# A change to a kernel

A Trainium2 kernel in raw Bass. Each change is traced through the code before it is run; then its result is given, and at the end why.

## The inputs

From the reference program:

~~~python
kernel_name = 'mk_recurrent_d4_jaxref_r4_0c06dc'
~~~

The reference program's inputs, by name, type and shape:

~~~text
L0_attn_x: float32 [8, 512, 256]
L0_attn_W_in: float32 [256, 1024]
L0_attn_conv_w: float32 [512, 1, 4]
L0_attn_conv_b: float32 [512]
L0_attn_W_x: float32 [512, 96]
L0_attn_W_dt: float32 [64, 512]
L0_attn_b_dt: float32 [512]
L0_attn_A_log: float32 [512, 16]
L0_attn_D: float32 [512]
L0_attn_W_out: float32 [512, 256]
L0_ffn_U1: float32 [256, 64]
L0_ffn_V1: float32 [64, 1024]
L0_ffn_b1: float32 [1024]
L0_ffn_U2: float32 [1024, 64]
L0_ffn_V2: float32 [64, 256]
L0_ffn_b2: float32 [256]
L1_attn_Wq_l: float32 [256, 256]
L1_attn_Wk_l: float32 [256, 256]
L1_attn_Wv_l: float32 [256, 256]
L1_attn_Wo_l: float32 [256, 256]
L1_attn_Wq_g: float32 [256, 256]
L1_attn_Wk_g: float32 [256, 256]
L1_attn_Wv_g: float32 [256, 256]
L1_attn_Wo_g: float32 [256, 256]
L1_ffn_Wr: float32 [8, 256]
L1_ffn_We: float32 [8, 256, 256]
L2_attn_w_qkv: float32 [768, 256]
L2_attn_w_out: float32 [256, 256]
L2_ffn_gate_w: float32 [8, 256]
L2_ffn_w1: float32 [8, 256, 1024]
L2_ffn_w2: float32 [8, 1024, 256]
L3_attn_wq: float32 [256, 256]
L3_attn_bq: float32 [256]
L3_attn_wk: float32 [256, 256]
L3_attn_bk: float32 [256]
L3_attn_wv: float32 [256, 256]
L3_attn_bv: float32 [256]
L3_attn_wo: float32 [256, 256]
L3_attn_bo: float32 [256]
L3_ffn_W_r: float32 [256, 256]
L3_ffn_W_k: float32 [256, 256]
L3_ffn_W_v: float32 [256, 256]
L3_ffn_mu_r: float32 [256]
L3_ffn_mu_k: float32 [256]
~~~

## The kernel

This version passes the check below. Parts that the changes do not touch are left out, as marked.

~~~python
import concourse.bass as bass
from concourse import mybir
from contextlib import ExitStack
import math
F32 = mybir.dt.float32
BF16 = mybir.dt.bfloat16
ALU = mybir.AluOpType
ACT = mybir.ActivationFunctionType
AX = mybir.AxisListType
P = 128
NB, T, D = 8, 512, 256
TT = T // P
DT = D // P
LN_EPS = 1e-5
DMA = 16
class Chip:
    def __init__(self, nc, stage, side=None):
        self.nc, self.stage, self.side, self.stack, self.sems = nc, stage, side, ExitStack(), []
# ... lines 19 to 25 left out
    def sb(self, name, shape, dtype=F32):
        return self.stack.enter_context(self.nc.sbuf_tensor(f"{self.stage}_{name}", list(shape), dtype, side=self.side))
    def psum(self):
        return self.stack.enter_context(self.nc.psum_tensor(f"{self.stage}_psum", [P, 8, 512], F32))
    def sem(self, name):
        self.sems.append(self.nc.alloc_semaphore(f"{self.stage}_{name}"))
        return self.sems[-1]
# ... lines 33 to 41 left out
def wait_past(eng, sem, count):
    if not isinstance(count, int) or count > 0:
        eng.wait_ge(sem, count)
# ... lines 45 to 56 left out
    def step(instruction):
        instruction.then_inc(sem, 1)
        count[0] += 1
        eng.wait_ge(sem, count[0])
# ... lines 61 to 68 left out
class LayerNorm:
# ... lines 70 to 75 left out
        self.xn = c.sb("xn", [P, TT, D])
        self.eps_set, self.stats_ready, self.begun, self.var_ready, self.std_ready, self.rstd_ready, self.ready = (
            c.sem(f"ln_{n}") for n in ("eps_set", "stats_ready", "begun", "var_ready", "std_ready", "rstd_ready", "xn"))
    def dve_setup(self, dve):
        dve.memset(self.eps[:, :], LN_EPS).then_inc(self.eps_set, 1)
# ... lines 81 to 92 stand in the diff
        for i in range(TT):
            dve.tensor_scalar(self.xn[:, i], x[:, i], self.moments[:, i, 0:1], self.rstd[:, i:i + 1],
                              ALU.subtract, ALU.mult).then_inc(self.ready, 1)
    def act(self, act, b):
# ... lines 97 to 113 left out
class Turned:
    def __init__(self, c, ps, ident, pairs):
        self.ps, self.ident, self.pairs = ps, ident, pairs
        self.done, self.copied = c.sem("turn_done"), c.sem("turn_copied")
    def pe(self, pe):
        for n, (src, _) in enumerate(self.pairs):
            if n >= 4:
                pe.wait_ge(self.copied, n - 3)
            pe.transpose(self.ps[:, n % 4, 0:P], src, self.ident[:, :]).then_inc(self.done, 1)
        pe.wait_ge(self.copied, len(self.pairs))
    def act(self, act):
        for n, (_, dst) in enumerate(self.pairs):
            act.wait_ge(self.done, n + 1)
            act.copy(dst, self.ps[:, n % 4, 0:P]).then_inc(self.copied, 1)
# ... lines 128 to 133 left out
class Split:
    TILES = 2 * DT
    STORES = TILES * NPART
    def __init__(self, c, q_parts, k_parts):
# ... lines 138 to 140 left out
        self.parts = c.sb("parts", [P, self.TILES, NPART, T], BF16)
        self.copied, self.high, self.rest_ready, self.middle, self.ready, self.stored = (
            c.sem(f"split_{n}") for n in ("copied", "high", "rest", "middle", "ready", "stored"))
# ... lines 144 to 153 left out
    def act(self, act, b, n, bank, **how):
        act.wait_ge(self.rest_ready, b * self.TILES + n + 1)
        act.activation(self.full[:, n], bank, ACT.Identity, **how).then_inc(self.copied, 1)
    def act_middle(self, act, b):
        for n in range(self.TILES):
            act.wait_ge(self.rest_ready, b * self.TILES + n + 1 + self.TILES)
            act.copy(self.parts[:, n, 1], self.rest[:, n]).then_inc(self.middle, 1)
    def dve(self, dve, b, n):
        dve.wait_ge(self.copied, b * self.TILES + n + 1 + self.TILES)
        if n == 0:
            dve.wait_ge(self.stored, (b + 1) * self.STORES * DMA)
        dve.tensor_copy(self.parts[:, n, 0], self.full[:, n]).then_inc(self.high, 1)
        dve.wait_ge(self.high, b * self.TILES + n + 1)
        dve.wait_ge(self.ready, b * self.TILES + n + 1)
        dve.tensor_tensor(self.rest[:, n], self.full[:, n], self.parts[:, n, 0], ALU.subtract).then_inc(self.rest_ready, 1)
    def pool(self, pool, b, n):
        pool.wait_ge(self.middle, b * self.TILES + n + 1)
        pool.tensor_tensor(self.parts[:, n, 2], self.rest[:, n], self.parts[:, n, 1], ALU.subtract).then_inc(self.ready, 1)
    def sp(self, sp, b, n):
# ... lines 173 to 175 left out
        for part in range(NPART):
            row = (part if n < DT else NPART - 1 - part) * HD
            dst = to[b, row:row + HD, m * heads * T:(m + 1) * heads * T].rearrange("e (h t) -> h e t", h=heads)
            sp.dma_start(dst, self.parts[:, n, part]).then_inc(self.stored, DMA)
class DirectSplit:
    TILES = 2 * DT
    STORES = TILES * NPART
    def __init__(self, c, q_parts, k_parts, rest=None, slots=1):
        self.q_parts, self.k_parts, self.slots = q_parts, k_parts, slots
        self.rest = c.sb("rest", [P, self.TILES, T]) if rest is None else rest
        self.parts = [c.sb(f"parts{slot}", [P, self.TILES, NPART, T], BF16) for slot in range(slots)]
        self.high, self.rest_ready, self.middle, self.ready = (
            c.sem(f"split_{n}") for n in ("high", "rest", "middle", "ready"))
# ... lines 189 to 194 left out
    def wait_stored(self, eng, b, slot=0):
# ... lines 196 to 198 left out
    def act_high(self, act, b, n, bank, bias=None, slot=0):
        if n == 0:
            self.wait_stored(act, b, slot)
        high = self.parts[slot][:, n, 0]
        if bias is None:
            act.copy(high, bank).then_inc(self.high, 1)
        else:
            act.activation(high, bank, ACT.Identity, bias=bias).then_inc(self.high, 1)
    def act_middle(self, act, b, slot=0):
        for n in range(self.TILES):
            act.wait_ge(self.rest_ready, b * self.TILES + n + 1)
            act.copy(self.parts[slot][:, n, 1], self.rest[:, n]).then_inc(self.middle, 1)
    def dve(self, dve, b, n, bank, bias=None, slot=0):
        dve.wait_ge(self.high, b * self.TILES + n + 1)
        dve.wait_ge(self.ready, b * self.TILES + n + 1)
        high = self.parts[slot][:, n, 0]
        if bias is None:
            dve.tensor_tensor(self.rest[:, n], bank, high, ALU.subtract).then_inc(self.rest_ready, 1)
        else:
            dve.scalar_tensor_tensor(self.rest[:, n], bank, bias, high, ALU.add, ALU.subtract).then_inc(self.rest_ready, 1)
    def pool(self, pool, b, n, slot=0):
        pool.wait_ge(self.middle, b * self.TILES + n + 1)
        pool.tensor_tensor(self.parts[slot][:, n, 2], self.rest[:, n], self.parts[slot][:, n, 1],
                           ALU.subtract).then_inc(self.ready, 1)
    def sp(self, sp, b, n, slot=0):
# ... lines 224 to 226 left out
        for part in range(NPART):
            row = (part if n < DT else NPART - 1 - part) * HD
            dst = to[b, row:row + HD, m * heads * T:(m + 1) * heads * T].rearrange("e (h t) -> h e t", h=heads)
            sp.dma_start(dst, self.parts[slot][:, n, part]).then_inc(self.stored[slot], DMA)
def load_stack(sp, dst, parts, b, g, k_side, loaded):
    row = 0
    for first_q, n, first_k in STACK:
        first = first_k if k_side else first_q
        sp.dma_start(dst[row:row + n * HD], parts[b, first * HD:(first + n) * HD, g * GH * T:(g + 1) * GH * T].rearrange(
# ... lines 236 to 261 left out
class Context:
# ... lines 263 to 267 left out
        self.out_turned, self.inverted, self.scaled_ready, self.ready = (
            c.sem(n) for n in ("out_turned", "den_inverted", "out_scaled", "ctx"))
    def dve_setup(self, dve):
        for sem in (self.out_turned, self.scaled_ready, self.ready):
# ... lines 272 to 274 left out
    def turn(self, dve, n, bank):
        dve.wait_ge(self.scaled_ready, n + 1)
        dve.transpose(self.turned[:, :], bank).then_inc(self.out_turned, 1)
    def scale_by(self, dve, b, g, den_inv):
# ... lines 279 to 286 left out
        dve.tensor_tensor(self.scaled[:, :].rearrange("p (c e) -> p c e", e=QUAD)[:, :, half], blocks[:, :, 0:HD],
                          den_inv.unsqueeze(2).broadcast_to([P, T // QUAD, HD]), ALU.mult).then_inc(self.scaled_ready, 1)
    def scale(self, dve, b, g):
        self.scale_by(dve, b, g, self.den_inv[:, :])
    def scale_in(self, dve, b, g, bank):
        self.scale_by(dve, b, g, bank[:, 0:T // QUAD])
# ... lines 293 to 298 left out
class TwoParts:
    def __init__(self, c, name, shape):
        self.high, self.low = (c.sb(f"{name}_{part}", shape, F32R) for part in ("high", "low"))
        self.rounded, self.ready = c.sem(f"{name}_rounded"), c.sem(f"{name}_parts")
    def take_high(self, dve, x, piece):
        dve.tensor_copy(self.high[piece], x).then_inc(self.rounded, 1)
    def take_low(self, dve, x, piece, count, begun=None):
        dve.wait_ge(self.rounded, count)
        if begun is not None:
            dve.sem_inc(begun, 1)
        dve.tensor_tensor(self.low[piece], x, self.high[piece], ALU.subtract).then_inc(self.ready, 1)
    def both(self, piece):
        return self.high[piece], self.low[piece]
def three_passes(pe, out, left, right, first, final):
    for n, (a, b) in enumerate(((0, 0), (0, 1), (1, 0))):
        last = pe.matmul(out, left[a], right[b], start=(first and n == 0), stop=(final and n == 2))
    return last
DI, DS, TAPS, RANK = 512, 16, 4, 64
MT = DI // P
F0, R0 = 1024, 64
FT0 = F0 // P
def channels_tensor(nc, name):
# ... lines 321 to 323 left out
def skewed(eng, step):
    step(0, None, None, None, 0)
    step(1, 0, None, None, 1)
    step(2, 1, 0, None, 0)
    step(3, 2, 1, 0, 1)
    with eng.Fori(2, NB // 2) as pair:
        b = pair * 2
        step(b, b - 1, b - 2, b - 3, 0)
        step(b + 1, b, b - 1, b - 2, 1)
    step(None, NB - 1, NB - 2, NB - 3, 0)
    step(None, None, NB - 1, NB - 2, 1)
    step(None, None, None, NB - 1, 0)
def stage_mamba_in(nc, w, early, x_in, xc_out, z_out, dt_out, u_out, bc_out, low_out):
# ... lines 337 to 343 stand in the diff
        conv_w = c.sb("conv_w", [P, MT, TAPS])
        conv_b = c.sb("conv_b", [P, MT])
        b_dt = c.sb("b_dt", [P, MT])
# ... lines 347 to 354 stand in the diff
        xc = c.sb("xc", [P, 2, MT, T])
        z = c.sb("z", [P, MT, T])
        low = c.sb("low", [R0, T])
        xp = c.sb("xp", [RANK + 2 * DS, T])
        v = c.sb("v", [P, MT, T])
        expo = c.sb("expo", [P, MT, T])
# ... lines 361 to 374 stand in the diff
        W_LOADS, MADE = 7, 1
        def all_made(eng):
            eng.wait_ge(w_loaded, W_LOADS * DMA)
            eng.wait_ge(ident_made, 2)
            eng.wait_ge(made, MADE)
        def tiles(t):
            return t.rearrange("p (m t) -> p m t", m=MT)
        with nc.Block() as block:
            @block.sync
            def _(sp):
                def load_x(b):
# ... lines 386 to 392 stand in the diff
                    (conv_w[:, :, :], w["conv_w"].rearrange("(m p) a k -> p m (a k)", p=P)),
                ):
                    sp.dma_start(dst, src).then_inc(w_loaded, DMA)
                with nc.allow_non_contiguous_dma(reason="short vectors, once"):
                    for dst, src in ((conv_b, w["conv_b"]), (b_dt, w["b_dt"])):
                        sp.dma_start(dst[:, :], column(src, MT)).then_inc(w_loaded, DMA)
                    early.load_weights(sp)
                def step(first, second, third, fourth, slot, load_next=False):
# ... lines 401 to 417 stand in the diff
                        sp.dma_start(tiles(xc_out[second]), xc[:, 1 - slot]).then_inc(xc_stored, DMA)
                step(0, None, None, None, 0, True)
                step(1, 0, None, None, 1, True)
                step(2, 1, 0, None, 0, True)
                step(3, 2, 1, 0, 1, True)
                step(4, 3, 2, 1, 0, True)
                for stored in (dt_stored, u_stored):
# ... lines 425 to 428 left out
                sp.wait_ge(bc_stored, 4 * DMA)
# ... lines 430 to 437 left out
                step(None, None, NB - 1, NB - 2, 1)
                step(None, None, None, NB - 1, 0)
                for stored in (xc_stored, z_stored, dt_stored, u_stored, bc_stored, low_stored):
                    sp.wait_ge(stored, NB * DMA)
# ... lines 442 to 497 stand in the diff
            def _(dve):
# ... lines 499 to 586 stand in the diff
                            pe.wait_ge(xi_copied, second * MT + MT)
# ... lines 588 to 603 stand in the diff
                            pe.wait_ge(v_ready, third * MT + 3)
                        elif second is not None:
                            pe.wait_ge(xi_copied, second * MT + 3)
                        for k in range(DT):
                            for i in range(TT):
                                last = pe.transpose(ps[:, 1 + k, i * P:(i + 1) * P], xn[:, i, k * P:(k + 1) * P], ident[:, :])
                            last.then_inc(xt_done, 1)
                skewed(pe, step)
STEPS = DS * MT
RING = 4
CHUNK = 4
NCHUNK = DS // CHUNK
# ... lines 616 to 619 left out
Y_BANK, DECAY_BANK = 2, 4
# ... lines 621 to 627 left out
def beside_scan(eng, scan, ffn, finish, prepare):
    def batch(b, slot, before, after):
        for n in range(STEPS):
            if before:
                finish(n, b - 1, 1 - slot)
# ... lines 633 to 639 left out
    for n in range(STEPS):
        finish(n, NB - 1, 1)
def nothing(n, b, slot):
    pass
def on_pool(n):
    return n % DS in POOL_STATES
def pool_products(n):
    m, s = divmod(n, DS)
# ... lines 648 to 650 left out
class LateTiles:
# ... lines 652 to 667 left out
    def load(self, sp, nc, w, x_in):
        sp.dma_start(self.x, token_tiles(x_in, 0)).then_inc(self.x_loaded, DMA)
        for n, name in enumerate(("Wq_l", "Wk_l", "Wv_l")):
# ... lines 671 to 676 left out
class ScanTiles:
    DT_U, XC, Z = (0, 1), (2,), (3,)
    EARLY_CHUNKS = 2
    def __init__(self, c, late, weights, channels_in, bc_in):
        self.weights, self.channels_in, self.bc_in = weights, channels_in, bc_in
        self.ident = c.sb("ident", [P, P])
        self.w_out = c.sb("w_out", [P, MT, D])
        self.v1 = c.sb("v1", [R0, F0])
        self.u2 = c.sb("u2", [P, FT0, R0])
        self.v2b = c.sb("v2b", [R0 + 1, D])
        self.a_neg = c.sb("a_neg", [P, MT, DS])
# ... lines 688 to 696 left out
    def complete(self, c):
        for tiles, n in zip(self.channels, ("dt", "u", "xc", "z")):
            tiles += [c.sb(f"{n}{k}", [P, MT, T]) for k in range(len(tiles), 2)]
        for tiles, n in ((self.b_all, "b"), (self.c_all, "c")):
            tiles += [c.sb(f"{n}_all{k}", [P, CHUNK, T]) for k in range(self.EARLY_CHUNKS, NCHUNK)]
    W_LOADS = 7
    def load_weights(self, sp):
        w = self.weights
# ... lines 705 to 707 left out
        for dst, src in (
# ... lines 709 to 711 left out
            (self.v2b[0:R0, :], w["V2"]),
            (self.v2b[R0:R0 + 1, :], w["b2"].rearrange("(a n) -> a n", a=1)),
# ... lines 714 to 738 left out
def stage_mamba_scan(nc, early, late, w_late, x_in, low_in, x_out):
    with Chip(nc, "mamba") as c:
# ... lines 741 to 743 left out
        dt, u, xc, z = early.channels
# ... lines 745 to 748 left out
        low = c.sb("low", [R0, T])
# ... lines 750 to 753 left out
        ps = c.psum()
# ... lines 755 to 766 left out
        with nc.Block() as block:
# ... lines 768 to 862 left out
            def _(dve):
# ... lines 864 to 876 left out
                def scan(n, b, slot):
# ... lines 878 to 882 left out
                    bank = ps[:, DECAY_BANK + n % RING]
# ... lines 884 to 894 left out
                def finish(n, b, slot):
                    if n == 5:
                        gated(b, slot, MT - 1)
                    if n in GATE_STEPS:
                        j = GATE_STEPS.index(n)
                        half = halves(TT)[j]
                        bank = ps[:, j].rearrange("p (i d) -> p i d", d=D)
# ... lines 902 to 913 left out
            def _(pe):
# ... lines 915 to 952 left out
                def finish(n, b, slot):
                    if PROJ_STEP <= n < PROJ_STEP + 2 * TT:
                        i, half = divmod(n - PROJ_STEP, 2)
                        if half == 0 and i == 0:
                            pe.wait_ge(y_gated, b * MT + MT)
                            pe.wait_ge(gate_ready, b + 1)
                        for m in (2 * half, 2 * half + 1):
                            last = pe.matmul(ps[:, i // 2, i % 2 * D:(i % 2 + 1) * D], z[slot][:, m, i * P:(i + 1) * P],
                                             w_out[:, m], start=(m == 0), stop=(m == MT - 1))
                        if half == 1 and i % 2 == 1:
                            last.then_inc(s_done, 1)
# ... lines 964 to 1002 left out
def stage_chunks(nc, w, late, x_in, xn, q_parts, k_parts, v, gate, chunks, means_out, means):
    with Chip(nc, "chunks_shared") as c:
        tiles = ChunkTiles(c)
        stage_chunks_in(nc, w, late, tiles, x_in, xn, q_parts, k_parts, v, gate)
        stage_chunks_attend(nc, tiles, xn, q_parts, k_parts, v, chunks, means_out, means)
def stage_chunks_in(nc, w, late, attention, x_in, xn_out, q_out, k_out, v_out, gate_out):
    with Chip(nc, "chunks_in") as c:
# ... lines 1010 to 1015 left out
        ln = LayerNorm(c)
        xn = ln.xn
        xn_t = c.sb("xn_t", [P, DT, T])
# ... lines 1019 to 1023 left out
        ps = c.psum()
# ... lines 1025 to 1027 left out
        xn_parts = TwoParts(c, "xn_t", [P, 2, DT, T])
# ... lines 1029 to 1032 left out
        xt_done, xt_copied, qk_done, v_done, v_copied, logits_done = (
            c.sem(n) for n in ("xt_done", "xt_copied", "qk_done", "v_done", "v_copied", "logits_done"))
# ... lines 1035 to 1042 left out
        with nc.Block() as block:
# ... lines 1044 to 1134 left out
            def _(dve):
# ... lines 1136 to 1144 left out
                def take_low(b, slot):
                    for m in range(DT):
                        xn_parts.take_low(dve, xn_t[:, m], (slice(None), slot, m), b * DT + m + 1)
# ... lines 1148 to 1283 left out
def stage_chunks_attend(nc, attention, xn_in, q_in, k_in, v_in, chunks_out, means_out, chunk_means):
    with Chip(nc, "chunks") as c:
# ... lines 1286 to 1297 left out
        ps = c.psum()
# ... lines 1299 to 1327 left out
        with nc.Block() as block:
# ... lines 1329 to 1350 left out
            def _(act):
# ... lines 1352 to 1368 left out
                def finish(b, more):
                    act.wait_ge(chunks_ready, b * 2 + 3)
                    act.dma_start(token_tiles(chunks_out, b), chunks[:, :, :]).then_inc(chunks_stored, DMA)
                    if more:
                        load_xn(act, b + 1)
# ... lines 1374 to 1379 left out
                def step(b, g, first, before, ended, done, rest):
                    if g is not None:
                        for pair in range(PAIRS):
                            exp(b, g, pair)
                        if not (g == NG - 1 and first is None):
                            nxt = (b, g + 1) if g + 1 < NG else (b + 1, 0)
                            shifts(*nxt, range(GH))
                    if rest is not None:
                        finish(rest, g is not None)
                        finish_means(rest)
# ... lines 1390 to 1394 left out
            def _(dve):
# ... lines 1396 to 1416 left out
                def add_xn(b, j):
# ... lines 1418 to 1422 left out
                    tiles = slice(2 * j, 2 * j + 2)
# ... lines 1424 to 1452 left out
            def _(pe):
# ... lines 1454 to 1503 left out
                def project(b, j, shifted):
                    if j == 0:
                        pe.wait_ge(context.ready, b * GP + GP + 1)
                    if shifted:
                        if j == 0:
                            pe.wait_ge(p_ready, (b * NG + NG + 2) * PAIRS + PAIRS)
                        else:
                            pe.wait_ge(max_copied, (b * NG + NG + 2) * GH + 2 * GH)
                    for i in (2 * j, 2 * j + 1):
                        for gp in range(GP):
                            last = pe.matmul(ps[:, PROJ_BANKS[j], i % 2 * D:(i % 2 + 1) * D], context.ctx[:, gp, i * P:(i + 1) * P],
                                             wo[:, gp], start=(gp == 0), stop=(gp == GP - 1))
                    last.then_inc(proj_done, 1)
# ... lines 1517 to 1552 left out
        R = self.ROWS
        self.weights, self.means_in, self.out = weights, means_in, out
# ... lines 1555 to 1582 left out
        step = in_turn(pool, self.made)
# ... lines 1584 to 1593 left out
        R = self.ROWS
# ... lines 1595 to 1603 left out
        R = self.ROWS
# ... lines 1605 to 1613 left out
        R, s, top, den = self.ROWS, self.s, self.top, self.den
# ... lines 1615 to 1638 left out
        R = self.ROWS
# ... lines 1640 to 1646 left out
        for bank, weight in ((1, self.wk), (2, self.wq)):
# ... lines 1648 to 1665 left out
        R = self.ROWS
# ... lines 1667 to 1772 left out
        self.probs_in, self.xn_in, self.weights = probs_in, xn_in, w
# ... lines 1774 to 1816 left out
    def dve(self, dve, n):
        k, op = divmod(n, self.OPS)
        eight = slice(8 * k, 8 * k + 8)
        if n == 0:
            dve.wait_ge(self.probs_loaded, DMA)
        else:
            dve.wait_ge(self.top_step, n)
        if op == 0:
            dve.max(self.best[:, eight], self.work[:, :]).then_inc(self.top_step, 1)
        elif op == 1:
            dve.max_index(self.place[:, eight], self.best[:, eight], self.work[:, :]).then_inc(self.top_step, 1)
        else:
            dve.match_replace(self.work[:, :], self.best[:, eight], self.work[:, :], -1.0).then_inc(self.top_step, 1)
# ... lines 1830 to 1832 left out
def stage_causal(nc, w, means, choice, x_in, chunks, context, gate, x_out, xn, q_parts, k_parts, v, s_out, probs):
    with Chip(nc, "causal_shared") as c:
        tiles = CausalTiles(c)
        stage_causal_in(nc, w, tiles, means, x_in, chunks, context, gate, x_out, xn, q_parts, k_parts, v, probs)
        stage_causal_attend(nc, tiles, choice, q_parts, k_parts, v, s_out)
def stage_causal_in(nc, w, attention, means, x_in, chunks_in, context_in, gate_in, x_out, xn_out, q_out, k_out, v_out, probs_out):
    with Chip(nc, "causal_in") as c:
# ... lines 1840 to 1851 left out
        ln = LayerNorm(c)
        xn = ln.xn
        xn_t = c.sb("xn_t", [P, DT, T])
# ... lines 1855 to 1858 left out
        ps = c.psum()
# ... lines 1860 to 1867 left out
        xt_done, xt_copied, qk_done, v_done, v_copied, gate_done = (
            c.sem(n) for n in ("xt_done", "xt_copied", "qk_done", "v_done", "v_copied", "gate_done"))
# ... lines 1870 to 2086 left out
def stage_causal_attend(nc, attention, choice, q_in, k_in, v_in, s_out):
    with Chip(nc, "causal") as c:
# ... lines 2089 to 2097 left out
        ps = c.psum()
# ... lines 2099 to 2129 left out
        with nc.Block() as block:
# ... lines 2131 to 2151 left out
            def _(act):
# ... lines 2153 to 2168 left out
                def finish(b, j):
                    if j == 0:
                        act.wait_ge(s_stored, b * DMA + DMA)
                    act.wait_ge(proj_done, b * 2 + j + 1)
                    act.copy(so[:, 2 * j:2 * j + 2, :], ps[:, 7].rearrange("p (i n) -> p i n", n=D)).then_inc(proj_copied, 1)
                    if j == 1:
                        act.wait_ge(proj_copied, b * 2 + 3)
                        act.dma_start(token_tiles(s_out, b), so[:, :, :]).then_inc(s_stored, DMA)
                def step(b, g, first, before, ended, done):
                    for kt in range(TT):
                        if g is not None:
                            exp(b, g, kt)
                        if kt < 2 and g is not None and not (g == NG - 1 and first is None):
                            nxt = (b, g + 1) if g + 1 < NG else (b + 1, 0)
                            shifts(*nxt, range(2 * kt, 2 * kt + 2))
                        if done is not None and kt >= 2:
                            finish(done, kt - 2)
# ... lines 2186 to 2246 left out
            def _(pe):
# ... lines 2248 to 2268 left out
                def second_scores(b, g, kt, pair):
# ... lines 2270 to 2273 left out
                    for j in range(2):
                        bank = ps[:, 2 + n % 2 * 2 + j]
# ... lines 2276 to 2289 left out
                def project(b, j, shifted):
                    if j == 0:
                        pe.wait_ge(context.ready, b * GP + GP + 1)
                        if shifted:
                            pe.wait_ge(max_copied, b * NG * GH + (NG + 3) * GH + GH)
                    pe.wait_ge(proj_copied, b * 2 + j + 1)
                    for i in (2 * j, 2 * j + 1):
                        for gp in range(GP):
                            last = pe.matmul(ps[:, 7, i % 2 * D:(i % 2 + 1) * D], context.ctx[:, gp, i * P:(i + 1) * P], wo[:, gp],
                                             start=(gp == 0), stop=(gp == GP - 1))
                    last.then_inc(proj_done, 1)
# ... lines 2301 to 2323 left out
        ps = c.psum()
# ... lines 2325 to 2327 left out
def experts_gather(nc, choice, ps, prob_t, place_t, slots):
    with Chip(nc, "gather") as c:
        ident, token, best, place_f, place_all, xn, in_loaded = (
            choice.ident, choice.token, choice.best, choice.place_f, choice.place_all, choice.xn, choice.in_loaded)
        xn_parts = TwoParts(c, "xn", [P, 2, TT, D])
        picks = c.sb("picks", [P, 2, TT, NE2 * TOP2], F32R)
        turn_done, turn_copied = c.sem("turn_done"), c.sem("turn_copied")
        ready, done, copied, copy_begun = (c.sem(n) for n in ("ready", "done", "copied", "copy_begun"))
# ... lines 2336 to 2510 left out
def experts_scatter(nc, distance, x_in, s_in, x_out, ps, tokens, place_t, slots):
    with Chip(nc, "scatter") as c:
# ... lines 2513 to 2518 left out
        ready, begun, done, gate_ready, gated, added = (
            c.sem(n) for n in ("ready", "begun", "done", "gate_ready", "gated", "added"))
        with nc.Block() as block:
# ... lines 2522 to 2540 left out
            def _(pool):
                pool.sem_inc(added, 4)
                with pool.Fori(0, NB // 2) as i:
                    for r in range(2):
                        for j in range(2):
                            tiles = slice(2 * j, 2 * j + 2)
# ... lines 2547 to 2550 left out
                        for j in range(2):
                            tiles = slice(2 * j, 2 * j + 2)
# ... lines 2553 to 2602 left out
def stage_distance(nc, w, weights, x_in, q_parts, k_parts, q2, k2, v, gate, x_out):
    with Chip(nc, "distance_shared") as c:
        tiles = AttentionTiles(c, weights.wo)
        stage_distance_in(nc, weights, tiles, x_in, q_parts, k_parts, q2, k2, v, gate)
        stage_distance_attend(nc, w, tiles, x_in, q_parts, k_parts, q2, k2, v, gate, x_out)
def stage_distance_in(nc, weights, attention, x_in, q_out, k_out, q2_out, k2_out, v_out, gate_out):
    with Chip(nc, "distance_in") as c:
# ... lines 2610 to 2613 left out
        ln = LayerNorm(c)
        xn = ln.xn
        xn_t = c.sb("xn_t", [P, DT, 1 + T])
# ... lines 2617 to 2625 left out
        ps = c.psum()
        split = DirectSplit(c, q_out, k_out, slots=2)
        w_parts = TwoParts(c, "w", [P, V + 1, DT, D])
        xn_parts = TwoParts(c, "xn_t", [P, DT, T])
# ... lines 2630 to 2632 left out
        xt_done, xt_copied, qk_done, v_done, v_copied = (
            c.sem(n) for n in ("xt_done", "xt_copied", "qk_done", "v_done", "v_copied"))
# ... lines 2635 to 2764 left out
                def step(ins):
                    ins.then_inc(filled, 1)
                    count[0] += 1
                    dve.wait_ge(filled, count[0])
# ... lines 2769 to 2776 left out
                def take_low(b):
                    for m in range(DT):
                        dve.wait_ge(xt_copied, b * DT + m + 1)
                        xn_parts.take_low(dve, xn_t[:, m, 1:], (slice(None), m), b * DT + m + 1)
# ... lines 2781 to 2909 left out
        ps = c.psum()
# ... lines 2911 to 3179 left out
                def project(b, i, mid):
                    if i == 0:
                        pe.wait_ge(context.ready, b * GP + GP + 1)
                        if mid is not None:
                            pe.wait_ge(least_copied, mid[0] * NG + mid[1] + 1)
                    if i % 2 == 0 and proj_bank(b, i // 2) == 7:
                        pe.wait_ge(proj_copied, b * 2 + i // 2 + 1)
                    for gp in range(GP):
                        last = pe.matmul(ps[:, proj_bank(b, i // 2), i % 2 * D:(i % 2 + 1) * D],
                                         context.ctx[:, gp, i * P:(i + 1) * P], wo[:, gp],
                                         start=(gp == 0), stop=(gp == GP - 1))
                    last.then_inc(proj_done, 1)
# ... lines 3192 to 3217 left out
        scratch(n, (NB, T, D)) for n in ("x1", "x2", "x3", "xn1", "chunks", "gate1", "xn2", "s2", "gate3"))
# ... lines 3219 to 3223 left out
    xc, z, dt, u = (channels_tensor(nc, n) for n in ("xc", "z", "dt", "u"))
    bc, low = scratch("bc", (NB, 2 * DS, T)), scratch("low", (NB, R0, T))
# ... lines 3226 to 3256 left out
~~~

## The check

Each version is built for the chip and then run in the instruction-level simulator with its race detector on. The run must end, and the outputs must be finite and agree with the reference within bounds. A version can fail by a data race, a semaphore race, a deadlock, NaN or inf, wrong values, a read of memory that it has not written, or a refusal by the build. The simulator fills memory that was never written with NaN and refuses most reads of bytes that still belong to an earlier tile.

## Change 1, to the kernel above

~~~diff
--- before.py
+++ after.py
@@ -81,12 +81,16 @@
     def act_setup(self, act):
         act.wait_ge(self.eps_set, 1)
     def dve(self, dve, b, x):
+        self.take_stats(dve, b, x)
+        self.take_xn(dve, b, x)
+    def take_stats(self, dve, b, x):
         for i in range(TT):
             dve.bn_stats(self.stats[:, i], x[:, i]).then_inc(self.stats_ready, 1)
         dve.wait_ge(self.stats_ready, b * TT + TT)
         dve.sem_inc(self.begun, 1)
         for i in range(TT):
             dve.bn_aggr(self.moments[:, i], self.stats[:, i]).then_inc(self.var_ready, 1)
+    def take_xn(self, dve, b, x):
         dve.wait_ge(self.std_ready, b + 1)
         dve.reciprocal(self.rstd[:, :], self.std[:, :]).then_inc(self.rstd_ready, 1)
         dve.wait_ge(self.rstd_ready, b + 1)
@@ -337,7 +341,6 @@
     with Chip(nc, "mamba_in") as c:
         ident, ident_made = early.ident, early.ident_made
         eps = c.sb("eps", [P, 1])
-        w_in = c.sb("w_in", [P, DT, 2 * DI])
         w_x = c.sb("w_x", [P, MT, RANK + 2 * DS])
         w_dt = c.sb("w_dt", [RANK, DI])
         u1 = c.sb("u1", [P, DT, R0])
@@ -347,8 +350,8 @@
         x = c.sb("x", [P, TT, D])
         ln = LayerNorm(c)
         xn = ln.xn
-        xn_t = c.sb("xn_t", [P, DT, T])
-        w_z_parts = TwoParts(c, "w_z", [P, DT, DI])
+        w_in_parts = TwoParts(c, "w_in", [P, DT, 2 * DI])
+        u1_parts = TwoParts(c, "u1", [P, DT, R0])
         xn_parts = TwoParts(c, "xn_t", [P, DT, T])
         xi = c.sb("xi", [P, MT, TAPS - 1 + T])
         conv = c.sb("conv", [P, MT, T])
@@ -361,14 +364,15 @@
         one_more = c.sb("one_more", [P, MT, T])
         dt = c.sb("dt", [P, MT, T])
         u = c.sb("u", [P, MT, T])
+        w_in = expo[:, :, :].rearrange("p (k j) t -> p k (j t)", k=DT)
         ps = c.psum()
         w_loaded, made = c.sem("w_loaded"), c.sem("made")
         x_loaded, xc_stored, z_stored, dt_stored, u_stored, bc_stored, low_stored = (
             c.sem(n) for n in ("x_loaded", "xc_stored", "z_stored", "dt_stored", "u_stored", "bc_stored", "low_stored"))
         xt_done, xi_done, z_done, low_done, xp_done, dt_done = (
             c.sem(n) for n in ("xt_done", "xi_done", "z_done", "low_done", "xp_done", "dt_done"))
-        xt_copied, xi_copied, z_ready, low_copied, xp_copied = (
-            c.sem(n) for n in ("xt_copied", "xi_copied", "z_ready", "low_copied", "xp_copied"))
+        xi_copied, z_ready, low_copied, xp_copied = (
+            c.sem(n) for n in ("xi_copied", "z_ready", "low_copied", "xp_copied"))
         conv_step, xc_ready = c.sem("conv_step"), c.sem("xc_ready")
         v_ready, sp_abs, sp_exp, sp_up, sp_err, sp_ln, sp_relu, dt_ready, u_ready = (
             c.sem(n) for n in ("v_ready", "sp_abs", "sp_exp", "sp_up", "sp_err", "sp_ln", "sp_relu", "dt_ready", "u_ready"))
@@ -386,7 +390,7 @@
                     sp.dma_start(x[:, :, :], token_tiles(x_in, b)).then_inc(x_loaded, DMA)
                 load_x(0)
                 for dst, src in (
-                    (w_in[:, :, :], w["W_in"].rearrange("(k p) n -> p k n", p=P)),
+                    (w_in, w["W_in"].rearrange("(k p) n -> p k n", p=P)),
                     (w_x[:, :, :], w["W_x"].rearrange("(k p) n -> p k n", p=P)),
                     (w_dt[:, :], w["W_dt"]),
                     (u1[:, :, :], w["U1"].rearrange("(k p) n -> p k n", p=P)),
@@ -401,17 +405,19 @@
                     if load_next:
                         sp.wait_ge(ln.ready, first * TT + TT)
                         load_x(first + 1)
+                    if third is not None:
+                        sp.wait_ge(xp_copied, third + 1)
+                        sp.dma_start(bc_out[third], xp[RANK:RANK + 2 * DS, :]).then_inc(bc_stored, DMA)
                     if fourth is not None:
                         sp.wait_ge(dt_ready, fourth * MT + MT)
                         sp.dma_start(tiles(dt_out[fourth]), dt[:, :, :]).then_inc(dt_stored, DMA)
-                        sp.wait_ge(u_ready, fourth * MT + MT)
-                        sp.dma_start(tiles(u_out[fourth]), u[:, :, :]).then_inc(u_stored, DMA)
-                    if third is not None:
-                        sp.wait_ge(xp_copied, third + 1)
-                        sp.dma_start(bc_out[third], xp[RANK:RANK + 2 * DS, :]).then_inc(bc_stored, DMA)
                     if second is not None:
                         sp.wait_ge(low_copied, second + 1)
                         sp.dma_start(low_out[second], low[:, :]).then_inc(low_stored, DMA)
+                    if fourth is not None:
+                        sp.wait_ge(u_ready, fourth * MT + MT)
+                        sp.dma_start(tiles(u_out[fourth]), u[:, :, :]).then_inc(u_stored, DMA)
+                    if second is not None:
                         sp.wait_ge(z_ready, second * 2 + 2)
                         sp.dma_start(tiles(z_out[second]), z[:, :, :]).then_inc(z_stored, DMA)
                         sp.wait_ge(xc_ready, second * MT + MT)
@@ -442,56 +448,64 @@
             @block.gpsimd
             def _(pool):
                 make_identity(pool, ident, ident_made)
+                def step(first, second, third, fourth, slot):
+                    if fourth is not None:
+                        pool.wait_ge(sp_ln, fourth + 1)
+                        pool.wait_ge(sp_relu, fourth * MT + MT)
+                        for m in range(MT):
+                            pool.tensor_tensor(dt[:, m], dt[:, m], u[:, m], ALU.add).then_inc(dt_ready, 1)
+                        for m in range(MT):
+                            pool.wait_ge(dt_ready, fourth * MT + m + 1)
+                            pool.tensor_tensor(u[:, m], dt[:, m], xc[:, 1 - slot, m], ALU.mult).then_inc(u_ready, 1)
+                skewed(pool, step)
             @block.scalar
             def _(act):
                 ln.act_setup(act)
                 all_made(act)
-                def xi_copies(b, tiles):
-                    for m in tiles:
-                        act.wait_ge(xi_done, b * MT + m + 1)
-                        act.copy(xi[:, m, TAPS - 1:], ps[:, m]).then_inc(xi_copied, 1)
                 def step(first, second, third, fourth, slot):
                     if second is not None:
-                        xi_copies(second, (0, 1))
+                        for m in range(MT):
+                            act.wait_ge(xi_done, second * MT + m + 1)
+                            act.copy(xi[:, m, TAPS - 1:], ps[:, m]).then_inc(xi_copied, 1)
                     if first is not None:
                         ln.act(act, first)
-                    if second is not None:
-                        xi_copies(second, (2, 3))
                     if third is not None:
                         act.wait_ge(xp_done, third + 1)
                         wait_past(act, bc_stored, third * DMA)
                         act.copy(xp[:, :], ps[0:RANK + 2 * DS, 4]).then_inc(xp_copied, 1)
-                    if second is not None:
-                        act.wait_ge(low_done, second + 1)
-                        wait_past(act, low_stored, second * DMA)
-                        act.copy(low[:, :], ps[0:R0, 4]).then_inc(low_copied, 1)
+                    if fourth is not None:
+                        act.wait_ge(sp_up, fourth * MT + MT)
+                        wait_past(act, u_stored, fourth * DMA)
+                        act.activation(u[:, :, :], one_more[:, :, :], ACT.Ln).then_inc(sp_ln, 1)
                     if third is not None:
-                        wait_past(act, dt_ready, third * MT)
+                        wait_past(act, sp_relu, third * MT)
                         for m in range(MT):
                             act.wait_ge(dt_done, third * MT + m + 1)
                             act.activation(v[:, m], ps[:, m], ACT.Identity, bias=b_dt[:, m:m + 1]).then_inc(v_ready, 1)
                         act.wait_ge(v_ready, third * MT + MT)
                         act.activation(expo[:, :, :], v[:, :, :], ACT.Abs).then_inc(sp_abs, 1)
+                    if second is not None:
+                        act.wait_ge(low_done, second + 1)
+                        wait_past(act, low_stored, second * DMA)
+                        act.copy(low[:, :], ps[0:R0, 0]).then_inc(low_copied, 1)
                     if first is not None:
                         for m in range(DT):
                             act.wait_ge(xt_done, first * DT + m + 1)
-                            act.copy(xn_t[:, m], ps[:, 1 + m]).then_inc(xt_copied, 1)
+                            act.copy(xn_parts.high[:, m], ps[:, 1 + m]).then_inc(xn_parts.rounded, 1)
                     if third is not None:
                         act.wait_ge(sp_abs, third + 1)
                         act.activation(expo[:, :, :], expo[:, :, :], ACT.Exp, scale=-1.0).then_inc(sp_exp, 1)
                     if second is not None:
+                        wait_past(act, z_stored, second * DMA)
+                        act.wait_ge(z_done, second * MT + MT - 1)
+                        act.activation(z[:, 1:4], ps[:, 5:8], ACT.Silu).then_inc(z_ready, 1)
                         act.wait_ge(z_done, second * MT + MT)
-                        wait_past(act, z_stored, second * DMA)
-                        act.activation(z[:, 0], ps[:, 0], ACT.Silu).then_inc(z_ready, 1)
-                        act.activation(z[:, 1:4], ps[:, 5:8], ACT.Silu).then_inc(z_ready, 1)
+                        act.activation(z[:, 0], ps[:, 4], ACT.Silu).then_inc(z_ready, 1)
                         wait_past(act, xc_stored, second * DMA - DMA)
                         wait_past(act, u_ready, second * MT - MT)
                         for m in range(MT):
                             act.wait_ge(conv_step, second * TAPS * MT + (TAPS - 1) * MT + m + 1)
                             act.activation(xc[:, 1 - slot, m], conv[:, m], ACT.Silu, bias=conv_b[:, m:m + 1]).then_inc(xc_ready, 1)
-                    if third is not None:
-                        act.wait_ge(sp_err, third * MT + MT)
-                        act.activation(one_more[:, :, :], one_more[:, :, :], ACT.Ln).then_inc(sp_ln, 1)
                 skewed(act, step)
                 early.act(act)
             @block.vector
@@ -499,88 +513,80 @@
                 ln.dve_setup(dve)
                 dve.memset(xi[:, :, 0:TAPS - 1], 0.0).then_inc(made, 1)
                 all_made(dve)
-                for k in range(DT):
-                    w_z_parts.take_high(dve, w_in[:, k, DI:], (slice(None), k))
-                for k in range(DT):
-                    w_z_parts.take_low(dve, w_in[:, k, DI:], (slice(None), k), k + 1)
-                def finish(b, slot):
-                    dve.wait_ge(sp_ln, b + 1)
-                    wait_past(dve, dt_stored, b * DMA)
-                    wait_past(dve, u_stored, b * DMA)
-                    for m in range(MT):
-                        dve.wait_ge(sp_relu, b * MT + m + 1)
-                        dve.tensor_tensor(dt[:, m], v[:, m], one_more[:, m], ALU.add).then_inc(dt_ready, 1)
-                    for m in range(MT):
-                        dve.wait_ge(dt_ready, b * MT + m + 1)
-                        dve.tensor_tensor(u[:, m], dt[:, m], xc[:, slot, m], ALU.mult).then_inc(u_ready, 1)
+                for n, (parts, weights) in enumerate(((w_in_parts, w_in), (u1_parts, u1))):
+                    for k in range(DT):
+                        parts.take_high(dve, weights[:, k], (slice(None), k))
+                    for k in range(DT):
+                        parts.take_low(dve, weights[:, k], (slice(None), k), k + 1)
                 def step(first, second, third, fourth, slot):
-                    if second is not None:
-                        for k in range(DT):
-                            dve.wait_ge(xt_copied, second * DT + k + 1)
-                            xn_parts.take_high(dve, xn_t[:, k], (slice(None), k))
-                        for k in range(DT):
-                            xn_parts.take_low(dve, xn_t[:, k], (slice(None), k), second * DT + k + 1)
                     if first is not None:
                         dve.wait_ge(x_loaded, first * DMA + DMA)
-                        wait_past(dve, xt_done, first * DT)
-                        ln.dve(dve, first, x)
+                        ln.take_stats(dve, first, x)
                     if fourth is not None:
-                        finish(fourth, 1 - slot)
-                    if second is not None:
-                        wait_past(dve, xc_ready, second * MT)
-                        for k in range(TAPS):
-                            for m in range(MT):
-                                if k == 0:
-                                    dve.wait_ge(xi_copied, second * MT + m + 1)
-                                    dve.tensor_scalar(conv[:, m], xi[:, m, 0:T], conv_w[:, m, 0:1], None, ALU.mult).then_inc(conv_step, 1)
-                                else:
-                                    dve.wait_ge(conv_step, second * TAPS * MT + (k - 1) * MT + m + 1)
-                                    dve.scalar_tensor_tensor(conv[:, m], xi[:, m, k:k + T], conv_w[:, m, k:k + 1], conv[:, m],
-                                                             ALU.mult, ALU.add).then_inc(conv_step, 1)
-                    if third is not None:
-                        wait_past(dve, dt_ready, third * MT)
-                        dve.wait_ge(sp_exp, third + 1)
+                        wait_past(dve, sp_ln, fourth)
+                        wait_past(dve, dt_stored, fourth * DMA)
+                        dve.wait_ge(sp_exp, fourth + 1)
                         for m in range(MT):
                             dve.tensor_scalar(one_more[:, m], expo[:, m], 1.0, None, ALU.add).then_inc(sp_up, 1)
                         for m in range(MT):
-                            dve.wait_ge(sp_up, third * MT + m + 1)
+                            dve.wait_ge(sp_up, fourth * MT + m + 1)
                             dve.scalar_tensor_tensor(expo[:, m], one_more[:, m], 1.0, expo[:, m], ALU.subtract,
                                                      ALU.subtract).then_inc(sp_err, 1)
                         for m in range(MT):
-                            dve.wait_ge(sp_err, third * MT + m + 1)
-                            dve.scalar_tensor_tensor(v[:, m], v[:, m], 0.0, expo[:, m], ALU.max, ALU.subtract).then_inc(sp_relu, 1)
+                            dve.wait_ge(sp_err, fourth * MT + m + 1)
+                            dve.scalar_tensor_tensor(dt[:, m], v[:, m], 0.0, expo[:, m], ALU.max, ALU.subtract).then_inc(sp_relu, 1)
+                    def taps(k):
+                        for m in range(MT):
+                            if k == 0:
+                                dve.wait_ge(xi_copied, second * MT + m + 1)
+                                dve.tensor_scalar(conv[:, m], xi[:, m, 0:T], conv_w[:, m, 0:1], None, ALU.mult).then_inc(conv_step, 1)
+                            else:
+                                dve.wait_ge(conv_step, second * TAPS * MT + (k - 1) * MT + m + 1)
+                                dve.scalar_tensor_tensor(conv[:, m], xi[:, m, k:k + T], conv_w[:, m, k:k + 1], conv[:, m],
+                                                         ALU.mult, ALU.add).then_inc(conv_step, 1)
+                    if second is not None:
+                        wait_past(dve, xc_ready, second * MT)
+                        for k in range(2):
+                            taps(k)
+                    if first is not None:
+                        wait_past(dve, xt_done, first * DT)
+                        ln.take_xn(dve, first, x)
+                    if second is not None:
+                        for k in range(2, TAPS):
+                            taps(k)
+                    if first is not None:
+                        for k in range(DT):
+                            dve.wait_ge(xn_parts.rounded, first * DT + k + 1)
+                            dve.tensor_tensor(xn_parts.low[:, k], ps[:, 1 + k], xn_parts.high[:, k], ALU.subtract).then_inc(xn_parts.ready, 1)
                 skewed(dve, step)
             @block.tensor
             def _(pe):
                 all_made(pe)
-                def project(bank, m, side, done):
+                def project(bank, m, parts, done):
                     for k in range(DT):
-                        if side == 0:
-                            last = pe.matmul(ps[:, bank], w_in[:, k, m * P:(m + 1) * P], xn_t[:, k], start=(k == 0),
-                                             stop=(k == DT - 1))
-                            continue
-                        last = three_passes(pe, ps[:, bank],
-                                            w_z_parts.both((slice(None), k, slice(m * P, (m + 1) * P))),
-                                            xn_parts.both((slice(None), k)), k == 0, k == DT - 1)
+                        last = three_passes(pe, bank, parts.both((slice(None), k, m)), xn_parts.both((slice(None), k)),
+                                            k == 0, k == DT - 1)
                     last.then_inc(done, 1)
+                def columns(side, m):
+                    return slice(side * DI + m * P, side * DI + (m + 1) * P)
                 def step(first, second, third, fourth, slot):
                     if second is not None:
-                        pe.wait_ge(xt_copied, second * DT + DT)
+                        pe.wait_ge(xn_parts.ready, second * DT + DT)
+                        pe.wait_ge(w_in_parts.ready, DT)
                         wait_past(pe, v_ready, (second - 1) * MT)
-                        wait_past(pe, z_ready, second * 2 - 1)
+                        wait_past(pe, low_copied, second)
                         for m in range(MT):
-                            project(m, m, 0, xi_done)
+                            project(ps[:, m], columns(0, m), w_in_parts, xi_done)
                     if third is not None:
                         pe.wait_ge(xc_ready, third * MT + MT)
-                        pe.wait_ge(low_copied, third + 1)
+                        pe.wait_ge(z_ready, third * 2 + 2)
                         for m in range(MT):
                             last = pe.matmul(ps[0:RANK + 2 * DS, 4], w_x[:, m], xc[:, slot, m], start=(m == 0), stop=(m == MT - 1))
                         last.then_inc(xp_done, 1)
                     if second is not None:
                         wait_past(pe, z_ready, second * 2)
-                        pe.wait_ge(w_z_parts.ready, DT)
-                        pe.wait_ge(xn_parts.ready, second * DT + DT)
-                        project(5, 1, 1, z_done)
+                        for m in range(1, MT):
+                            project(ps[:, 4 + m], columns(1, m), w_in_parts, z_done)
                     if third is not None:
                         pe.wait_ge(xp_copied, third + 1)
                         if second is not None:
@@ -588,16 +594,13 @@
                         for m in range(MT):
                             pe.matmul(ps[:, m], w_dt[:, m * P:(m + 1) * P], xp[0:RANK, :], start=True, stop=True).then_inc(dt_done, 1)
                     if second is not None:
-                        for k in range(DT):
-                            last = pe.matmul(ps[0:R0, 4], u1[:, k], xn_t[:, k], start=(k == 0), stop=(k == DT - 1))
-                        last.then_inc(low_done, 1)
-                        project(6, 2, 1, z_done)
-                        project(7, 3, 1, z_done)
+                        project(ps[:, 4], columns(1, 0), w_in_parts, z_done)
+                        pe.wait_ge(u1_parts.ready, DT)
                         if third is not None:
                             pe.wait_ge(v_ready, third * MT + 1)
                         else:
                             pe.wait_ge(xi_copied, second * MT + 1)
-                        project(0, 0, 1, z_done)
+                        project(ps[0:R0, 0], slice(0, R0), u1_parts, low_done)
                     if first is not None:
                         pe.wait_ge(ln.ready, first * TT + TT)
                         if third is not None:
~~~

### Trace

1. Hunks in order.
 - LayerNorm: `dve` is split into `take_stats` and `take_xn`.
 - Buffers: `w_in`, `xn_t` and `w_z_parts` go; `w_in_parts` and `u1_parts` come; `w_in` becomes a view of `expo`.
 - Semaphore `xt_copied` goes.
 - SP: bc store first, then dt, low, u, z, xc.
 - Pool: new `step` makes dt and u from `dt`, `u`, `xc`.
 - ACT: low is read from bank 0, xn high from banks 1-2, Ln goes into `u` one step later, z waits are split.
 - DVE: softplus moves to `fourth`, taps are split in two, xn low is read from PSUM.
 - PE: three-pass products everywhere; z0 in bank 4, low in bank 0.

2. Space. Per partition the removed buffers are 8 KiB (`w_in`) + 4 (`xn_t`) + 8 (`w_z_parts`). Those added are 16 (`w_in_parts`) + 1 (`u1_parts`). The total shrinks.

3. Does anything overwrite `w_in` in `expo` before DVE has split it? The view is [P, 2, 1024], equal to 2*DI. The first `expo` write is Abs with third=0, after `v_ready`, which follows `dt_done`. PE had already passed `pe.wait_ge(w_in_parts.ready, DT)`. Both take_low instructions, the last readers, are complete by then. Ordered.

4. xn parts. ACT writes `high[:, k]` from bank 1+k. DVE waits `rounded` at first*DT+k+1 and reads the same bank, so while ACT is on bank 2, DVE is on bank 1: no collision. The DVE subtract has one PSUM input and one SBUF input, which is legal. PE reuses banks 1-2 after `xn_parts.ready` at second*DT+DT. Old `high` and `low` are last read by projections issued before the transposes that raise `xt_done`; the Trainium skill's tensor engine page says that matmuls complete in program order. Closed.

5. Banks 0-4.
 - Low in bank 0 is written after `v_ready` third*MT+1 (or `xi_copied` second*MT+1). The next xi product waits `low_copied` at second, exactly the previous batch.
 - Bank 4: xp waits `z_ready` third*2+2, both z activations of that batch. z0 then waits `xp_copied` third+1.
 - Banks 5-7: PE waits `z_ready` second*2. ACT waits `z_done` 3 and then 4 for second=0, matching m=1,2,3 and then 0.
 - Bank 3 is covered by `v_ready` (second-1)*MT.
 
 No collision.

6. Deadlock at step 3, with (first, second, third, fourth) = (3,2,1,0). DVE: stats, then `sp_exp`>=1, given by ACT in step 2. It raises `sp_up` to 4, so ACT's Ln runs; `sp_relu` 4 then lets ACT write v for batch 1. Taps 0 and 1 need `xi_copied`, which comes earlier in ACT's step. `take_xn` needs `std_ready` from `ln.act`, also earlier. Pool needs `sp_ln`>=1 and `sp_relu`>=4, both reached. ACT's wait on `u_ready` 2*4-4=4 is met by Pool in this step. SP's moved waits follow the same order. No cycle.

7. Other reuse.
 - `one_more`: DVE waits `sp_ln` at fourth, so the old Ln read has ended.
 - `v` and `expo`: ACT waits `sp_relu` third*MT.
 - `u`: ACT waits `u_stored` fourth*DMA, which follows the old `u_ready`.
 - `xc` slot b%2: ACT waits `xc_stored` for batch b-2, and `u_ready` (b-1)*MT covers Pool's read of b-2.
 - `conv`: `xc_ready` second*MT.
 - `xi`: ACT's `conv_step` waits of the previous step.

8. `dt`. Previously DVE made both dt and u. Now DVE writes it: `dve.scalar_tensor_tensor(dt[:, m], v[:, m], 0.0, expo[:, m], ...)`. Pool adds `u`, then reads it again: `pool.tensor_tensor(u[:, m], dt[:, m], xc[:, 1 - slot, m], ALU.mult).then_inc(u_ready, 1)`. There is one dt buffer. Does DVE's write for fourth=1 (step 4) wait for Pool's products of batch 0 (step 3), that is `u_ready`>=4?

9. DVE's waits in step 4 before that write are, beside its own `stats_ready`:
 - `x_loaded` 5*DMA: SP issued this load at the top of its step 3, before its `u_ready`>=4.
 - `wait_past(dve, sp_ln, 1)`: ACT's Ln of batch 0, which Pool itself waits for before it starts.
 - `wait_past(dve, dt_stored, 1*DMA)`: the DMA follows `sp.wait_ge(dt_ready, 4)`, so it orders Pool's adds. `dt_ready` is raised by the adds, not by the products. SP's own `u_ready`>=4 wait comes after the dt and low stores.
 - `sp_exp`>=2: ACT's Exp for batch 1 in step 3. In that step ACT's `wait_past(act, u_ready, second * MT - MT)` stands after Exp.
 - `sp_up` and `sp_err`: DVE's own.

10. Indirect routes through DVE's step 3. `xc_ready`>=8 comes from ACT's step 2, whose `u_ready` count is 1*4-4=0. `xt_done` 3*DT is from PE's step 2. `std_ready` and `xn_parts.rounded` for first=3 come from ACT before its `u_ready` wait. `xi_copied` likewise. DVE's next `xc_ready` wait, count 3*4=12, would carry `u_ready`>=4, but it stands after the dt write in step 4. Nothing orders the pair.

11. Middle trip, fourth=b at step b+3: the waits give dt stored for b-1, Ln of b-1 and Exp of b; `u_ready` b*MT is absent from all of them. On the last trip, fourth=7, the same gap stands against batch 6. Only fourth=0 is free of it. Time usually separates the two, since Exp and other work lie between, so values may come out right, but that is not an order.

12. Pool internally: each product waits `dt_ready` fourth*MT+m+1, so its add has landed and `u[:, m]` may be overwritten. Those waits protect the RAW side only.

13. Forecast: space, banks, counts and progress hold up. The one fault found is the write-after-read on `dt` between Pool's u products and DVE's next batch, unordered from fourth=1 onward on every schedule. The race detector should report it before any value comparison; only a detector that judged by actual overlap in time would let it through.

Verdict before the run: it fails with a data race (chance of passing: 13 in 100).

### Result

The version failed with a data race.

~~~text
RaceCondition: Single-core race (core 0)
WRITE(mamba_in_dt) without proper synchronization with prior op READ(mamba_in_dt) which is Pool instruction #12, but this WRITE is only synchronized with Pool instructions through #11.
Prior Instruction I-209 :  PL TensorTensor wait:S[mamba_in_dt_ready]>=1 out=[dt.float32@mamba_in_u_set:[[2048, 128], [1, 512]]] in=[dt.float32@mamba_in_dt_set:[[2048, 128], [1, 512]], dt.float32@mamba_in_xc_set:[[4096, 128], [1, 512]]] op=AluOpType.mult  update:S[mamba_in_u_ready]++1
Current Instruction I-1023 : DVE TensorScalarPtr wait:S[mamba_in_sp_err]>=R[DVE_tmp_1006] out=[dt.float32@mamba_in_dt_set:[[2048, 128], [1, 512]]] in=[dt.float32@mamba_in_v_set:[[2048, 128], [1, 512]], 0, dt.float32@mamba_in_expo_set:[[2048, 128], [1, 512]]] op0=AluOpType.max reverse0=False op1=AluOpType.subtract reverse1=False apply_transpose=False is_tensor_scalar_addr=False is_scalar_tensor_tensor=True is_tensor_tensor_scan=False negate_second_output=False  update:S[mamba_in_sp_relu]++1
~~~

## Trying a fix

Steps 8 to 11 found it. Pool #12, waiting `dt_ready` >= 1, is batch 0's first product reading `dt`; DVE I-1023 is the next `dt` write, in the loop. #11 is likely the last add, ordered through `dt_stored`. DVE needs `u_ready` at `fourth * MT` as well.

~~~diff
--- before.py
+++ after.py
@@ -526,4 +526,5 @@
                         wait_past(dve, sp_ln, fourth)
                         wait_past(dve, dt_stored, fourth * DMA)
+                        wait_past(dve, u_ready, fourth * MT)
                         dve.wait_ge(sp_exp, fourth + 1)
                         for m in range(MT):
~~~

Each batch raises `u_ready` by MT, so the count `fourth * MT` covers every product of the earlier batches and skips the wait at batch 0. Those products need only `sp_ln` and `sp_relu` of the previous step, so no cycle arises. Later increments need this batch's `sp_relu`, which follows the wait. No space is added. What remains is a second race hidden behind this one; the recount of `u`, `xc`, `expo` and the banks shows none. Chance of passing: 88 in 100.

The patched version passed the check.

The run confirms that `wait_past(dve, u_ready, fourth * MT)` closes the race, with no deadlock or second fault; it was not run on a chip. The patch cures the fault. Standing before `sp_up`, it also holds back the `one_more` and `expo` writes, which do not need this order. "Those products need only `sp_ln` and `sp_relu`" leaves out the `dt_ready` wait of each product; Pool's own adds raise that count behind the same two waits, so there is still no cycle. That #11 is the last add follows from the message and the printed loops: #12 waits for `dt_ready` >= 1, so it is the first product, and the fourth add stands directly before it.

## Why change 1 failed

The deciding rule is in the message, and the Trainium skill's architecture overview agrees: engines run in parallel, and unsynchronised access to the same memory is a real hazard. A chip could compute `u` from the next batch's half-made `dt` (not run).

In the earlier kernel `finish` did the add into `dt` and the product on DVE. Before the next overwrite it did `wait_past(dve, u_stored, b * DMA)`, and SP issued each u store only after its wait on `u_ready`.

The trace in hindsight. Steps 8 to 10 decided it: they followed DVE's waits on other engines before the write and found the one count that was missing. One phrase in step 1 is false: PE's products are not three-pass everywhere, since the diff leaves the `w_x` and `w_dt` products as plain `pe.matmul` calls. Nothing later in the trace rests on it. The last sentence of step 12 holds for `dt` only: on `u` the same waits also order the product's write after the add's read.

Step 11's "Time usually separates the two" is an estimate that no run shows. The patched version's pass supports steps 2 to 7 on space, banks, `expo` reuse and absence of deadlock, as far as the simulator goes.

To carry over. When a reader of a single buffer moves to another engine, check that the next overwrite is ordered after that last read. A wait on a store that follows only an earlier step of the reader's engine does not cover it.
